# A change to a kernel

A Trainium2 kernel in raw Bass. Each change is traced through the code before it is run; then its result is given, and at the end why.

## The inputs

From the reference program:

~~~python
kernel_name = 'mk_flamingo_gated_d1_seqx_r4_68bb3c'
~~~

The reference program's inputs, by name, type and shape:

~~~text
x: float32 [16, 112, 512]
ctx_512: float32 [16, 375, 128]
g_xattn: float32 [1]
g_ffn: float32 [1]
L0_xattn_Wq: float32 [2048, 512]
L0_xattn_w_kc_q: float32 [16, 128, 384]
L0_xattn_w_kc_kv: float32 [16, 128, 128]
L0_xattn_W_qr: float32 [16, 384, 64]
L0_xattn_W_kr: float32 [16, 128, 64]
L0_xattn_Wo: float32 [512, 2048]
L0_ffn_gate_w: float32 [64, 512]
L0_ffn_gu_w: float32 [64, 256, 512]
L0_ffn_dp_w: float32 [64, 512, 128]
L0_ffn_sh_gate_w: float32 [128, 512]
L0_ffn_sh_up_w: float32 [128, 512]
L0_ffn_sh_down_w: float32 [512, 128]
L0_ffn_sh_gate1_w: float32 [1, 512]
~~~

## The kernel

This version passes the check below. Parts that the changes do not touch are left out, as marked.

~~~python
from contextlib import ExitStack
import numpy as np
import concourse.bass as bass
from concourse import mybir
F32 = mybir.dt.float32
F32R = mybir.dt.float32r
I32 = mybir.dt.int32
U32 = mybir.dt.uint32
ALU = mybir.AluOpType
ACT = mybir.ActivationFunctionType
AX_X = mybir.AxisListType.X
B, S, C = 16, 112, 512
L, D = 375, 128
H, K, Q, R = 16, 128, 384, 64
E, I, TOP = 64, 128, 8
# ... lines 16 to 23 stand in the diff
GT = GB * S
ROWS = H * S
RT = ROWS // P
TR = 96
MT = 3
CAP = TR * MT
# ... lines 30 to 34 left out
def rope_tables(length, dim):
    inv = (1.0 / np.float32(10000.0) ** (np.arange(0, dim, 2, dtype=np.float32) / np.float32(dim))).astype(np.float32)
    f = (np.arange(length, dtype=np.float32)[:, None] * inv[None, :]).astype(np.float32)
    sin = np.repeat(np.sin(f), 2, axis=-1).astype(np.float32)
    cos = np.repeat(np.cos(f), 2, axis=-1).astype(np.float32)
    return sin, cos
# ... lines 41 to 49 stand in the diff
    return {
        "c_cos_q": qt(cq), "c_sin_q": qt(sr), "c_cos_k": lt(ck), "c_sin_k": lt(skn),
        "c_ident": np.eye(P, dtype=np.float32),
        "c_before": tri,
        "c_ones": np.ones((S, P), np.float32),
        "c_expert": np.tile(np.arange(E, dtype=np.float32), (S, 1)),
        "c_token": np.ascontiguousarray(np.arange(B * S, dtype=np.float32).reshape(B, S).T),
        "c_minus_half": np.full((P, 1), -0.5, np.float32),
        "c_table": np.stack([B * S + np.arange(ENTRIES, dtype=np.float32) % CAP,
                             np.zeros(ENTRIES, np.float32)], axis=1),
        "c_expert_entries": np.tile(np.arange(E, dtype=np.float32) * CAP, (S, 1)),
# ... lines 61 to 68 stand in the diff
TURN_LAG, ATTEND_LAG = 4, 2
# ... lines 70 to 79 stand in the diff
NY = 2 * MT
GT_P, GT_R = STATIC // P, STATIC // TR
def between(g, slot):
    if g == 0:
        return []
    return [(step, (g - 1) * GB + i) for i in range(GB) for at, step in zip(SLOTS, STEPS) if 8 * i + at == slot]
def late_step(t):
    n = (t - HALF) // 2
    if t <= HALF or (t - HALF) % 2 == 0 or n >= 2 * len(STEPS):
        return None
    return STEPS[n % len(STEPS)], B - GB + n // len(STEPS)
# ... lines 91 to 99 stand in the diff
    g, t = n // (GB * RT), n % (GB * RT) + 2
    return "dve" if g == NG - 1 and HALF <= t else "pool"
# ... lines 102 to 116 left out
def build(nc, a, out):
    with ExitStack() as ctx:
        def kept(name, shape, dt=F32):
            return ctx.enter_context(nc.sbuf_tensor(name, shape, dt))
        def sem(name):
# ... lines 122 to 127 stand in the diff
        cos_q = kept("cos_q", [QW, QC, S])
        sin_q = kept("sin_q", [QW, QC, S])
        cos_k = kept("cos_k", [LP, LJ, D])
        sin_k = kept("sin_k", [LP, LJ, D])
        ident = kept("ident", [P, P])
        before = kept("before", [S, S])
        ones = kept("ones", [S, P])
        expert = kept("expert", [S, E])
# ... lines 136 to 148 left out
        wq = [sb(f"wq{i}", [P, CJ, K]) for i in range(NW)]
        wcq = [sb(f"wcq{i}", [K, Q]) for i in range(NW)]
        m_w = [sb(f"m_w{i}", [QW, QC, D]) for i in range(NW)]
        wq_s = [[sb(f"wq_s{i}{p}", [P, CJ, K], F32R) for p in "hl"] for i in range(2)]
        wcq_s = [[sb(f"wcq_s{i}{p}", [K, Q], F32R) for p in "hl"] for i in range(2)]
# ... lines 154 to 172 left out
        rank_sb = sb("rank_sb", [S, E])
        behind = sb("behind", [S, E])
        scratch_e = sb("scratch_e", [S, TOP, E])
        top = sb("top", [S, TOP])
        top_i = sb("top_i", [S, TOP], U32)
        pair = sb("pair", [S, 3, TOP])
# ... lines 179 to 190 left out
            q_sin = turn_sb("q_sin", [QW, QC, GT])
        prob = [sb(f"prob{i}", [P, L]) for i in range(NP)]
        prob_t = [[sb(f"prob_t{i}{p}", [LP, LJ, TB * P], F32R) for p in "hl"] for i in range(2)]
        with ExitStack() as fold:
# ... lines 195 to 199 left out
            folded = [fsb(f"folded{i}", [P, C]) for i in range(NF)]
# ... lines 201 to 228 left out
        s_fold_v, s_fold_a = sem("s_fold_v"), sem("s_fold_a")
        s_st = [sem(f"s_fold_st{i}") for i in range(NF)]
        s_wo = [sem(f"s_wo{i}") for i in range(NO)]
# ... lines 232 to 237 stand in the diff
        s_bn1, s_rs1, s_nm1 = sem("s_bn1"), sem("s_rs1"), sem("s_nm1")
        s_bn2, s_rs2, s_nm2 = sem("s_bn2"), sem("s_rs2"), sem("s_nm2")
        s_xt, s_xhi, s_xlow = sem("s_xt"), sem("s_xhi"), sem("s_xlow")
        s_wq_hi, s_wq_lo, s_wcq_hi, s_wcq_lo = sem("s_wq_hi"), sem("s_wq_lo"), sem("s_wcq_hi"), sem("s_wcq_lo")
        s_qp, s_hk_hi, s_hk_lo = sem("s_qp"), sem("s_hk_hi"), sem("s_hk_lo")
        s_ql, s_rope, s_radd = sem("s_ql"), sem("s_rope"), sem("s_radd")
# ... lines 244 to 250 left out
        s_x2tr, s_x2t, s_sh, s_sh_a, s_route = sem("s_x2tr"), sem("s_x2t"), sem("s_sh"), sem("s_sh_a"), sem("s_route")
# ... lines 252 to 287 left out
        def sync(sp):
            sp.dma_start(ident[:], a["c_ident"]).then_inc(s_first, 16)
            sp.dma_start(minus_half[:], a["c_minus_half"]).then_inc(s_first, 16)
            def load_x(b):
                if b >= NX:
# ... lines 293 to 307 stand in the diff
                    if n >= NW:
                        sp.wait_ge(s_qd, n - NW + 1)
                    sp.wait_ge(s_st[h % NF], 16 * (h // NF + 1))
                    sp.dma_start(m_w[n % NW][:], m_dram[h].rearrange("p (c d) -> p c d", d=D)).then_inc(s_mw_ld[n % NW], 16)
# ... lines 312 to 326 left out
            def finish(step, b):
                if step == "norm":
                    sp.wait_ge(s_nm2, b + 1)
                    sp.dma_start(xn2_dram[b * S:(b + 1) * S, :], xn2[:]).then_inc(s_xn2_st, 16)
                if step == "shared":
                    sp.wait_ge(s_route, NR * (b + 1))
                    sp.dma_start(out[b * S:(b + 1) * S, :], x_sb[b % NX][:]).then_inc(s_base_st[b % NX], 16)
# ... lines 334 to 339 left out
            for dst, src in ((cos_q, "c_cos_q"), (sin_q, "c_sin_q"), (cos_k, "c_cos_k"), (sin_k, "c_sin_k")):
                sp.dma_start(dst[:], a[src]).then_inc(s_const, 16)
# ... lines 342 to 345 left out
            for h in range(H):
                if h % 2:
# ... lines 348 to 354 stand in the diff
                load_wo(h)
# ... lines 356 to 359 left out
            for dst, src in ((before, "c_before"), (ones, "c_ones"), (expert, "c_expert"), (token, "c_token"),
                             (expert_entries, "c_expert_entries"), (expert_behind, "c_expert_behind"),
                             (token_w, "token_w"), (shared_out, "shared_out")):
                sp.dma_start(dst[:], a[src]).then_inc(s_late, 16)
            sp.dma_start(table, a["c_table"]).then_inc(s_zero, 16)
# ... lines 365 to 368 left out
                    load_v(p * H + h + NV)
# ... lines 370 to 378 stand in the diff
                        load_mw(g * H + h - 2 + NW)
                    for step, b in between(g, 2 * h + 1):
                        finish(step, b)
                for t in range(GB * RT + ALL_LAGS):
                    if g == NG - 1 and t == HALF:
                        passes(NG - 1)
                    if g == NG - 1 and late_step(t):
                        finish(*late_step(t))
                    if t < GB * RT:
                        b, i = g * GB + t // RT, t % RT
                        if i == 0 and b + GB < B:
                            load_x(b + GB)
# ... lines 391 to 397 left out
                sp.dma_start(w_dp[x % NE][:], a["w_dp"][x]).then_inc(s_ew[x % NE], 16)
# ... lines 399 to 406 stand in the diff
                finish(step, b)
            for step, b, _ in END:
                finish(step, b)
            wait_attention_over(sp)
            for rows, m in ((rows_p, P), (rows_r, TR)):
                sp.dma_start(rows[:].rearrange("n g m w -> n g (m w)"),
                             table[0:STATIC, :].rearrange("(g n m) w -> n g (m w)", g=2, m=m)).then_inc(s_index, 16)
# ... lines 414 to 427 left out
        def tensor(pe):
            def products(out_ap, weights, moving, first, last):
                (wh, wl), (mh, ml) = weights, moving
                pe.matmul(out_ap, wh, mh, start=first, stop=False)
                pe.matmul(out_ap, wh, ml, start=False, stop=False)
                return pe.matmul(out_ap, wl, mh, start=False, stop=last)
# ... lines 434 to 444 left out
            def turn_context(b):
# ... lines 446 to 450 left out
                elif b == B - GB + 1:
                    pe.wait_ge(s_route, NR * (B - GB))
# ... lines 453 to 457 left out
                    m = pe.transpose(bank[7][:, j * LP:(j + 1) * LP], kv_full[:, j, :], ident[0:LP, 0:LP])
# ... lines 459 to 465 stand in the diff
                    pe.wait_ge(s_xlow, (g + 1) * GB)
                    if g == 0:
                        pe.wait_ge(s_fold_a, H)
                        pe.wait_ge(s_fold_v, H)
                    else:
                        pe.wait_ge(s_exp, g * GB * RT)
                for j in range(CJ):
                    m = products(bank[0][:, 0:GT], [w[:, j, :] for w in wq_s[n % 2]],
                                 [x[:, j, :, :].rearrange("p b s -> p (b s)") for x in xn_t], j == 0, j == CJ - 1)
# ... lines 475 to 499 stand in the diff
                if t == 0:
# ... lines 501 to 507 left out
            def turn_tile(b, t):
                n = b * RT + t
                bk = 3 + n % 2
# ... lines 511 to 519 left out
            def attend(g, b, blk):
                n, width = b * NBK + blk, min(TB, RT - TB * blk) * P
                bk = 5 + n % 2
# ... lines 523 to 559 left out
            def finish(step, b, bk):
                if step == "turn":
                    pe.wait_ge(s_nm2, b + 1)
                    if b % GB == 0 and b < B - GB:
                        pe.wait_ge(s_x2, b + GB)
                    elif b == B - 2:
                        pe.wait_ge(s_x2, B)
                    elif b == B - GB:
                        pe.wait_ge(s_kt_lo, B - 1)
                    elif b < B - 1:
                        pe.wait_ge(s_route, NR * b)
                    else:
                        pe.wait_ge(s_x2t, b)
                    for j in range(CJ):
                        m = pe.transpose(bank[7][:, j * S:(j + 1) * S], xn2[:, j * P:(j + 1) * P], ident[0:S, 0:S])
# ... lines 575 to 589 stand in the diff
            for b in range(GB):
                turn_x(b)
            pe.wait_ge(s_fold_qr, 32)
            for h in range(H):
                bk = h % 8
                if h >= 8:
                    if h % 2:
                        pe.wait_ge(s_fold_v, (h - 8) // 2 + 1)
# ... lines 598 to 606 left out
            for h in range(H):
                bk = h % 8
# ... lines 609 to 615 left out
            for g in range(NG):
# ... lines 617 to 629 left out
                for t in range(GB * RT + ALL_LAGS):
                    if t < GB * RT:
                        score_tile(g, g * GB + t // RT, t % RT)
                    if g == NG - 1 and t == HALF:
                        project_out(NG - 1)
                    if g == NG - 1 and late_step(t):
                        finish(*late_step(t), 7)
                    if 0 <= t - TURN_LAG < GB * RT:
                        turn_tile(g * GB + (t - TURN_LAG) // RT, (t - TURN_LAG) % RT)
                    if attend_at(t):
                        b, blk = attend_at(t)
                        attend(g, g * GB + b, blk)
                    if t < GB * RT:
                        b, i = g * GB + t // RT, t % RT
                        if i == 7 and b + GB < B:
                            turn_x(b + GB)
                        if i == 11 and b + 1 < B:
                            turn_context(b + 1)
                project_out(g if g < NG - 1 else NG)
            for step, b in LATE_LEFT:
                finish(step, b, 7)
            for step, b, bk in END:
                finish(step, b, bk)
            wait_attention_over(pe)
            pe.matmul(bank[7][0:S, 0:E], ones[:, 0:S], count[:], start=True, stop=True).then_inc(s_total, 1)
# ... lines 655 to 665 left out
            def turn(x):
                for n in tiles_for(x):
                    bk = n % 3
# ... lines 669 to 720 left out
        def vector(dve):
# ... lines 722 to 740 left out
            def rope_context(b):
                hd = D // 2
                high, low = kv_r[b % 2]
# ... lines 744 to 752 left out
                dve.tensor_tensor(kv_full[:], kv_full[:], kv_tmp[:], ALU.add).then_inc(s_krope, 1)
# ... lines 754 to 756 left out
                dve.tensor_copy(high[:], kv_full[:]).then_inc(s_krope, 1)
                dve.wait_ge(s_krope, 6 * b + 5)
                dve.tensor_tensor(low[:], kv_full[:], high[:], ALU.subtract).then_inc(s_krope, 1)
            def turn_context(b):
# ... lines 761 to 787 stand in the diff
                dve.tensor_tensor(q_t[1][:, :, h, :], bank[5][:, 0:GT].rearrange("p (b s) -> p b s", b=GB),
                                  q_t[0][:, :, h, :], ALU.subtract).then_inc(s_qd_lo, 1)
            def score_tile(n):
# ... lines 791 to 794 left out
                dve.tensor_reduce(row_max[:, i:i + 1], bank[n % 3][:, 0:L], AX_X, ALU.max, negate=True).then_inc(s_max, 1)
# ... lines 796 to 808 left out
            def split_low(b, t):
                n = b * RT + t
                high, low = (p[:, :, (t % TB) * P:(t % TB + 1) * P] for p in prob_t[(b * NBK + t // TB) % 2])
# ... lines 812 to 848 left out
            def choose(b):
                at, lg = NR * b, logit[:, 0:E]
# ... lines 851 to 868 left out
                dve.tensor_copy(entry[b % 2][:, :, 0], token[:, b:b + 1].to_broadcast([S, TOP])).then_inc(s_route, 1)
            def place(b):
                at, ranks = NR * b, bank[7][0:S, 0:E]
                dve.wait_ge(s_sh, 4 * b + 2)
                dve.tensor_tensor(rank_sb[:], ranks, expert_entries[:], ALU.add).then_inc(s_route, 1)
                dve.scalar_tensor_tensor(behind[:], ranks, float(CAP), expert_behind[:], ALU.is_ge, ALU.mult)\
                   .then_inc(s_route, 1)
                dve.wait_ge(s_route, at + R_RANKED)
# ... lines 877 to 886 stand in the diff
                if step == "norm":
                    st = ln_stats[b % GB]
                    if b:
                        dve.wait_ge(s_xn2_st, 16 * b)
                        dve.wait_ge(s_x2tr, b)
                    dve.wait_ge(s_rs2, 2 * (b + 1))
                    dve.tensor_scalar(xn2[:], x_sb[b % NX][:], st[:, 6:7], st[:, 0:1], ALU.subtract, ALU.mult)\
                       .then_inc(s_nm2, 1)
                if step in ("router", "router out"):
                    router_out(b, bk)
                if step == "choose":
                    choose(b)
                if step == "place":
                    place(b)
                if step == "shared":
                    dve.wait_ge(s_sh, 4 * (b + 1))
                    dve.tensor_scalar(small[:, 1:2], small[:, 0:1], 1.0, 0.5, ALU.add, ALU.mult).then_inc(s_route, 1)
                    dve.wait_ge(s_route, at + R_POS + 1)
                    dve.tensor_tensor(small[:, 2:3], small[:, 1:2], tanh_g[0:S, 1:2], ALU.mult).then_inc(s_route, 1)
                    dve.wait_ge(s_route, at + R_POS + 2)
                    dve.scalar_tensor_tensor(x_sb[b % NX][:], bank[bk][0:S, :], small[:, 2:3], x_sb[b % NX][:],
                                             ALU.mult, ALU.add).then_inc(s_route, 1)
# ... lines 909 to 920 left out
            for h in range(1, H, 2):
# ... lines 922 to 928 stand in the diff
                dve.wait_ge(s_st[n % NF], 16 * (n // NF))
                dve.tensor_copy(folded[n % NF][:], bank[h % 8][:]).then_inc(s_fold_v, 1)
            turn_context(0)
# ... lines 932 to 938 stand in the diff
                    for step, b in between(g, 2 * h):
                        finish(step, b, 6)
# ... lines 941 to 946 left out
                for t in range(GB * RT + ALL_LAGS):
# ... lines 948 to 950 left out
                    if t < GB * RT:
                        score_tile(n)
                    if g == NG - 1 and t == HALF:
                        project_out(NG - 1)
                    if g == NG - 1 and late_step(t):
                        finish(*late_step(t), 7)
                    if attend_at(t - 1):
                        b, blk = attend_at(t - 1)
                        keep_context(g * GB + b, blk)
# ... lines 960 to 963 left out
                    if t < GB * RT:
# ... lines 965 to 970 left out
                        if b + GB < B:
# ... lines 972 to 975 left out
                            if i == 7:
                                turn_x(b + GB)
                project_out(g if g < NG - 1 else NG)
            for step, b in LATE_LEFT:
                finish(step, b, 7)
            for step, b, bk in END:
                finish(step, b, bk)
            wait_attention_over(dve)
            dve.wait_ge(s_total, 1)
            dve.tensor_reduce(total[:, 0:1], bank[7][0:S, 0:E], AX_X, ALU.max).then_inc(s_rounds, 1)
# ... lines 986 to 989 left out
            dve.tensor_scalar(total[:, 2:3], total[:, 1:2], ROUND, -ROUND, ALU.add, ALU.add).then_inc(s_rounds, 1)
# ... lines 991 to 999 left out
            def turn(x):
                for n in tiles_for(x):
                    high, low = (t[:, :, n % NXG * P:(n % NXG + 1) * P] for t in xg_t)
# ... lines 1003 to 1005 left out
            def split_expert(x):
                high, low = w_gu_s[x % 2]
                dve.wait_ge(s_ws_a, 2 * x + 1)
                dve.tensor_tensor(low[:], w_gu[x % NE][:], high[:], ALU.subtract).then_inc(s_ws_v, 1)
                high, low = w_dp_s[x % 3]
# ... lines 1011 to 1054 left out
        def scalar(act):
            def turn_x(b):
                act.wait_ge(s_xt, b + 1)
                if b >= GB:
                    act.wait_ge(s_qp, b // GB * H)
                act.activation(xn_t[0][:, :, b % GB, :], bank[7][:, 0:CJ * S].rearrange("p (j s) -> p j s", j=CJ),
                               ACT.Copy).then_inc(s_xhi, 1)
            def turn_context(b):
                act.wait_ge(s_kt, b + 1)
                if b >= 2:
# ... lines 1065 to 1080 stand in the diff
                    act.wait_ge(s_ql, QC * (n - 1))
                act.activation(q_hk[n % 2][0][:], bank[0][:, 0:GT], ACT.Copy).then_inc(s_hk_hi, 1)
# ... lines 1083 to 1092 left out
            def exponentials(n):
# ... lines 1094 to 1098 left out
                act.activation(prob[i][:], bank[n % 3][:, 0:L], ACT.Exp, bias=row_max[:, i:i + 1],
                               accum_out=row_sum[:, i:i + 1]).then_inc(s_exp, 1)
# ... lines 1101 to 1132 left out
            def finish(step, b, bk):
                if step == "turn":
                    act.wait_ge(s_x2tr, b + 1)
                    if b:
                        act.wait_ge(s_sh, 4 * (b - 1) + 1)
                    act.activation(xn2_t[:], bank[7][:, 0:CJ * S].rearrange("p (j s) -> p j s", j=CJ), ACT.Copy)\
                       .then_inc(s_x2t, 1)
                if step in ("router", "router out"):
                    router_out(b, bk)
                if step == "choose":
# ... lines 1143 to 1149 stand in the diff
            act.dma_start(wkr[:], a["w_kr"]).then_inc(s_fold_qr, 16)
# ... lines 1151 to 1154 left out
            for h in range(0, H, 2):
# ... lines 1156 to 1162 stand in the diff
                    act.wait_ge(s_fold, n + 1)
                    act.wait_ge(s_st[n % NF], 16 * (n // NF))
                    act.activation(folded[n % NF][:], bank[h % 8][:], ACT.Copy).then_inc(s_fold_a, 1)
                    act.wait_ge(s_fold_a, (H + h) // 2 + 1)
                else:
                    act.wait_ge(s_fold_v, (H + h) // 2 + 1)
                act.dma_start(v_dram[h], folded[n % NF][:]).then_inc(s_st[n % NF], 16)
            turn_context(0)
            for g in range(NG):
# ... lines 1172 to 1185 left out
                for t in range(GB * RT + ALL_LAGS):
                    n = g * GB * RT + t
                    if g == NG - 1 and t == HALF:
                        project_out(NG - 1)
                    if g == NG - 1 and late_step(t):
                        finish(*late_step(t), 7)
                    if attend_at(t - 1):
                        b, blk = attend_at(t - 1)
                        keep_context(g * GB + b, blk)
                    if 0 <= t - TURN_LAG < GB * RT:
# ... lines 1196 to 1200 left out
                    if t < GB * RT:
                        b, i = g * GB + t // RT, t % RT
                        if i == 7 and b + GB < B:
                            turn_x(b + GB)
                        if i == 11 and b + 1 < B:
                            turn_context(b + 1)
                project_out(g if g < NG - 1 else NG)
            for step, b in LATE_LEFT:
                finish(step, b, 7)
            for step, b, bk in END:
                finish(step, b, bk)
            wait_attention_over(act)
            def turn(x):
                for n in tiles_for(x):
# ... lines 1215 to 1217 left out
                    act.activation(xg_t[0][:, :, n % NXG * P:(n % NXG + 1) * P],
                                   bank[n % 3][:].rearrange("p (j t) -> p j t", j=CJ), ACT.Copy).then_inc(s_et_a, 1)
# ... lines 1220 to 1253 left out
            def body(eng, r, x):
# ... lines 1255 to 1260 left out
                eng.activation(y_sb[0][:], bank[6][0:TR, :], ACT.Copy, scale=l_entry[:, 1:2]).then_inc(lp["y"], 1)
            behind_loop(act, body)
        def gpsimd(pool):
            def spread(st, s_bn, s_rs, b):
                pool.wait_ge(s_bn, 2 * (b + 1))
                pool.tensor_scalar(st[:, 0:1], st[:, 7:8], EPS, None, ALU.add).then_inc(s_rs, 1)
# ... lines 1267 to 1280 stand in the diff
                if SCALED[n][0] == "pool":
                    pool.wait_ge(s_inv, n + 1)
                    pool.tensor_scalar(prob[i][:], prob[i][:], row_inv[:, i:i + 1], None, ALU.mult)\
# ... lines 1284 to 1287 left out
            def finish(step, b):
                half = {"scatter low": range(TOP // 2), "scatter high": range(TOP // 2, TOP)}.get(step, ())
                for k in half:
                    if k % (TOP // 2) == 0:
                        pool.wait_ge(s_route, NR * b + R_POS)
                        pool.wait_ge(s_zero, 48)
                    pool.indirect_dma_start(table, bass.IndirectOffsetOnAxis(ap=pos_i[b % 2][:, k:k + 1], axis=0),
                                            entry[b % 2][:, k, :], None).then_inc(s_tab[b % 2], 16)
# ... lines 1296 to 1298 left out
            split_wq(0)
# ... lines 1300 to 1305 stand in the diff
                    for step, b in between(g, 2 * h):
                        finish(step, b)
                    for step, b in between(g, 2 * h + 1):
                        finish(step, b)
                for t in range(GB * RT + ALL_LAGS):
                    if g == NG - 1 and t == HALF:
                        project_out(NG - 1)
                    if g == NG - 1 and late_step(t):
                        finish(*late_step(t))
                    if 0 <= t - 2 < GB * RT:
                        normalise(g * GB * RT + t - 2)
                    if t < GB * RT:
                        b, i = g * GB + t // RT, t % RT
                        if i == 2 and b + GB < B:
                            spread(ln_stats[GB], s_bn1, s_rs1, b + GB)
                project_out(g if g < NG - 1 else NG)
            for step, b in LATE_LEFT:
                finish(step, b)
            for step, b, _ in END:
                finish(step, b)
            wait_attention_over(pool)
            pool.wait_ge(s_index_v, 1)
# ... lines 1328 to 1334 left out
            def add(x):
# ... lines 1336 to 1374 left out
def lay_out(x, ctx_512, g_xattn, g_ffn, L0_xattn_Wq, L0_xattn_w_kc_q, L0_xattn_w_kc_kv, L0_xattn_W_qr, L0_xattn_W_kr,
            L0_xattn_Wo, L0_ffn_gate_w, L0_ffn_gu_w, L0_ffn_dp_w, L0_ffn_sh_gate_w, L0_ffn_sh_up_w, L0_ffn_sh_down_w,
            L0_ffn_sh_gate1_w):
    cut = lambda w: np.asarray(w).T.reshape(CJ, P, -1).transpose(1, 0, 2)
    arrays = {
        "x": np.asarray(x).reshape(B * S, C),
# ... lines 1381 to 1388 stand in the diff
        "token_w": cut(np.concatenate([np.asarray(w) for w in (L0_ffn_gate_w, L0_ffn_sh_gate1_w, L0_ffn_sh_gate_w,
                                                               L0_ffn_sh_up_w)])),
        "shared_out": np.asarray(L0_ffn_sh_down_w).T,
# ... lines 1392 to 1407 left out
~~~

## The check

Each version is built for the chip and then run in the instruction-level simulator with its race detector on. The run must end, and the outputs must be finite and agree with the reference within bounds. A version can fail by a data race, a semaphore race, a deadlock, NaN or inf, wrong values, a read of memory that it has not written, or a refusal by the build. The simulator fills memory that was never written with NaN and refuses most reads of bytes that still belong to an earlier tile.

## Change 1, to the kernel above

~~~diff
--- before.py
+++ after.py
@@ -16,8 +16,10 @@
 EPS = 1e-5
 P = 128
 CJ = C // P
-QC = 4
+QC = 3
 QW = Q // QC
+QH = Q // 2
+PERM = np.concatenate([np.arange(QW), QH + np.arange(QW), np.arange(QW, QH), QH + np.arange(QW, QH)])
 LJ, LP = 3, L // 3
 GB = 4
 NG = B // GB
@@ -41,9 +43,10 @@
 def shape_constants():
     sq, cq = rope_tables(S, Q)
     sk, ck = rope_tables(L, D)
-    half = Q // 2
-    sr = np.concatenate([-sq[:, :half], sq[:, half:]], axis=1)
+    sr = np.concatenate([-sq[:, :QH], sq[:, QH:]], axis=1)
     skn = np.concatenate([-sk[:, :D // 2], sk[:, D // 2:]], axis=1)
+    cq, sr = cq[:, PERM], sr[:, PERM]
+    sr[:, 2 * QW:] = np.concatenate([sr[:, -QW // 2:], sr[:, 2 * QW:-QW // 2]], axis=1)
     qt = lambda a: np.ascontiguousarray(a.T.reshape(QC, QW, S).transpose(1, 0, 2))
     lt = lambda a: np.ascontiguousarray(a.reshape(LJ, LP, D).transpose(1, 0, 2))
     tri = np.triu(np.ones((S, S), np.float32), 1)
@@ -61,8 +64,6 @@
         "c_expert_behind": np.tile(STATIC - CAP + np.arange(E, dtype=np.float32) * (ROUNDS * TR - CAP), (S, 1)),
         "c_pad_rows": np.zeros((CAP, C), np.float32),
     }
-ORDER = (0, 2, 1, 3)
-PLACE_OF = {c: i for i, c in enumerate(ORDER)}
 NQ = NG * H
 NBK = -(-RT // 4)
 TB = 4
@@ -70,10 +71,10 @@
 ALL_LAGS = TURN_LAG + ATTEND_LAG + 1
 HALF = GB // 2 * RT + ALL_LAGS
 PASSES = [tuple(range(g * GB, (g + 1) * GB)) for g in range(NG - 1)] + [(B - 4, B - 3), (B - 2, B - 1)]
-STEPS = ("norm", "turn", "router", "choose", "place", "shared", "scatter low", "scatter high")
-SLOTS = (1, 3, 5, 7, 7, 9, 9, 11)
-NR = 29
-R_LOGIT, R_VALUE, R_SHARED, R_MASK, R_SHIFT, R_RANKED, R_POS = 1, 2, 3, 7, 9, 15, 26
+STEPS = ("norm", "turn", "router", "choose", "rank", "place", "shared", "scatter low", "scatter high")
+SLOTS = (0, 1, 3, 4, 6, 7, 8, 9, 11)
+NR = 24
+R_LOGIT, R_VALUE, R_SHARED, R_MASK, R_SHIFT, R_RANKED, R_POS = 1, 2, 3, 7, 9, 15, 21
 NF, NO, NX, NW, NV, NP = 6, 4, 8, 2, 4, 4
 NE = 3
 NXG = RING * CAP // P
@@ -91,9 +92,12 @@
 LATE_LEFT = [(STEPS[n % len(STEPS)], B - GB + n // len(STEPS))
              for n in range((GB * RT + ALL_LAGS - HALF) // 2, 2 * len(STEPS))]
 B1, B2 = B - 2, B - 1
-END = ([(s, B1, 6) for s in STEPS[:3]] + [(s, B2, 5) for s in STEPS[:2]] + [(s, B1, 6) for s in STEPS[3:6]]
-       + [("router in", B2, 5)] + [(s, B1, 6) for s in STEPS[6:]] + [("router out", B2, 5)]
+END = ([(s, B1, 6) for s in STEPS[:3]] + [(s, B2, 5) for s in STEPS[:2]] + [(s, B1, 6) for s in STEPS[3:7]]
+       + [("router in", B2, 5)] + [(s, B1, 6) for s in STEPS[7:]] + [("router out", B2, 5)]
        + [(s, B2, 5) for s in STEPS[3:]])
+ROPES = 7
+def rope_done(m):
+    return ROPES * (m // QC) + (2, 4, 7)[m % QC]
 def scaled_by(n):
     if n % 2 == 0:
         return "act"
@@ -122,6 +126,8 @@
             return ctx.enter_context(nc.semaphore(name))
         bank = [ctx.enter_context(nc.psum_tensor(f"bank{i}", [P, 512], F32)) for i in range(8)]
         m_dram = nc.dram_tensor("m_dram", [H, QW, QC * D], F32).ap()
+        wq_dram = nc.dram_tensor("wq_dram", [H, 2, P, CJ, K], F32).ap()
+        wcq_dram = nc.dram_tensor("wcq_dram", [H, 2, K, Q], F32).ap()
         v_dram = nc.dram_tensor("v_dram", [H, D, C], F32).ap()
         xn2_dram = nc.dram_tensor("xn2_dram", [B * S + CAP, C], F32).ap()
         table = nc.dram_tensor("table", [ENTRIES, 2], F32).ap()
@@ -232,6 +238,8 @@
         s_x = [sem(f"s_x{i}") for i in range(NX)]
         s_wq_ld = [sem(f"s_wq_ld{i}") for i in range(NW)]
         s_wcq_ld = [sem(f"s_wcq_ld{i}") for i in range(NW)]
+        s_wq_st, s_wcq_st = sem("s_wq_st"), sem("s_wcq_st")
+        s_wq_in, s_wcq_in = [[sem(f"s_w{n}_in{i}") for i in range(2)] for n in ("q", "cq")]
         s_mw_ld = [sem(f"s_mw_ld{i}") for i in range(NW)]
         s_vl = [sem(f"s_vl{i}") for i in range(NV)]
         s_kv = sem("s_kv")
@@ -293,15 +301,41 @@
                     sp.wait_ge(s_base_st[b % NX], 16 * (b // NX))
                 sp.dma_start(x_sb[b % NX][:], a["x"][b * S:(b + 1) * S, :]).then_inc(s_x[b % NX], 16)
             def load_wq(n):
-                if n < NQ:
+                if n < H:
                     if n >= NW:
                         sp.wait_ge(s_wq_lo, n - NW + 1)
-                    sp.dma_start(wq[n % NW][:], a["w_q"][n % H]).then_inc(s_wq_ld[n % NW], 16)
+                    sp.dma_start(wq[n % NW][:], a["w_q"][n]).then_inc(s_wq_ld[n % NW], 16)
             def load_wcq(n):
-                if n < NQ:
+                if n < H:
                     if n >= NW:
                         sp.wait_ge(s_wcq_lo, n - NW + 1)
-                    sp.dma_start(wcq[n % NW][:], a["w_cq"][n % H]).then_inc(s_wcq_ld[n % NW], 16)
+                    sp.dma_start(wcq[n % NW][:], a["w_cq"][n]).then_inc(s_wcq_ld[n % NW], 16)
+            def store_wq(n):
+                if n < H:
+                    sp.wait_ge(s_wq_hi, n + 1)
+                    sp.wait_ge(s_wq_lo, n + 1)
+                    for p in range(2):
+                        sp.dma_start(wq_dram[n, p], wq_s[n % 2][p][:].bitcast(F32)).then_inc(s_wq_st, 16)
+            def store_wcq(n):
+                if n < H:
+                    sp.wait_ge(s_wcq_hi, n + 1)
+                    sp.wait_ge(s_wcq_lo, n + 1)
+                    for p in range(2):
+                        sp.dma_start(wcq_dram[n, p], wcq_s[n % 2][p][:].bitcast(F32)).then_inc(s_wcq_st, 16)
+            def reload_wq(n):
+                if H <= n < NQ:
+                    sp.wait_ge(s_qp, n - 1)
+                    if n == H:
+                        sp.wait_ge(s_wq_st, 32 * H)
+                    for p in range(2):
+                        sp.dma_start(wq_s[n % 2][p][:].bitcast(F32), wq_dram[n % H, p]).then_inc(s_wq_in[n % 2], 16)
+            def reload_wcq(n):
+                if H <= n < NQ:
+                    sp.wait_ge(s_ql, QC * (n - 1))
+                    if n == H:
+                        sp.wait_ge(s_wcq_st, 32 * H)
+                    for p in range(2):
+                        sp.dma_start(wcq_s[n % 2][p][:].bitcast(F32), wcq_dram[n % H, p]).then_inc(s_wcq_in[n % 2], 16)
             def load_mw(n):
                 if n < NQ:
                     h = n % H
@@ -348,7 +382,7 @@
                     sp.wait_ge(s_fold_v, h // 2 + 1)
                 else:
                     sp.wait_ge(s_fold_a, h // 2 + 1)
-                sp.dma_start(m_dram[h], folded[h % NF][0:QW, :]).then_inc(s_st[h % NF], 16)
+                sp.dma_start(m_dram[h], folded[h % NF][:, 0:QC * D]).then_inc(s_st[h % NF], 16)
             for n in range(NW):
                 load_mw(n)
             for h in range(NO, H):
@@ -370,9 +404,15 @@
             for g in range(NG):
                 for h in range(H + 2):
                     if h < H:
-                        if g * H + h + 1 < NQ:
-                            load_wq(g * H + h + 1 + NW)
-                        load_wcq(g * H + h + NW)
+                        n = g * H + h
+                        if h == 0 and g == 0:
+                            store_wq(0)
+                        store_wq(n + 1)
+                        load_wq(n + 1 + NW)
+                        reload_wq(n + 1)
+                        store_wcq(n)
+                        load_wcq(n + NW)
+                        reload_wcq(n + 1)
                     for step, b in between(g, 2 * h):
                         finish(step, b)
                     if h >= 2:
@@ -399,8 +439,8 @@
             sp.wait_ge(s_qp, NQ)
             sp.wait_ge(s_ql, QC * NQ)
             sp.wait_ge(s_qd, NQ)
-            sp.wait_ge(s_wq_lo, NQ)
-            sp.wait_ge(s_wcq_lo, NQ)
+            sp.wait_ge(s_wq_lo, H)
+            sp.wait_ge(s_wcq_lo, H)
             for x in range(NE):
                 load_expert(x)
             for step, b in LATE_LEFT:
@@ -459,7 +499,11 @@
                 m.then_inc(s_kt, 1)
             def project(g, h):
                 n = g * H + h
-                pe.wait_ge(s_wq_lo, n + 1)
+                if g:
+                    pe.wait_ge(s_wq_in[n % 2], 32 * ((n - H) // 2 + 1))
+                else:
+                    pe.wait_ge(s_wq_hi, n + 1)
+                    pe.wait_ge(s_wq_lo, n + 1)
                 if h:
                     pe.wait_ge(s_hk_lo, n)
                 else:
@@ -475,25 +519,30 @@
                 m.then_inc(s_qp, 1)
             def latent(g, h):
                 n = g * H + h
-                pe.wait_ge(s_wcq_lo, n + 1)
+                if g:
+                    pe.wait_ge(s_wcq_in[n % 2], 32 * ((n - H) // 2 + 1))
+                else:
+                    pe.wait_ge(s_wcq_hi, n + 1)
+                    pe.wait_ge(s_wcq_lo, n + 1)
                 pe.wait_ge(s_hk_lo, n + 1)
                 if h == 0 and g:
                     pe.wait_ge(s_pt_lo, g * GB * RT)
                     pe.wait_ge(s_x2, g * GB)
-                for i, c in enumerate(ORDER):
-                    if h:
-                        pe.wait_ge(s_rope, 8 * (n - 1) + 2 * (i + 1))
-                    products(bank[1 + c][0:QW, 0:GT], [w[:, c * QW:(c + 1) * QW] for w in wcq_s[n % 2]],
+                for c in range(QC):
+                    m = QC * n + c
+                    if m >= 4:
+                        pe.wait_ge(s_rope, rope_done(m - 4))
+                    products(bank[1 + m % 4][0:QW, 0:GT], [w[:, c * QW:(c + 1) * QW] for w in wcq_s[n % 2]],
                              [x[:] for x in q_hk[h % 2]], True, True).then_inc(s_ql, 1)
             def to_context(g, h):
                 n = g * H + h
                 pe.wait_ge(s_mw_ld[n % NW], 16 * (n // NW + 1))
                 if h:
                     pe.wait_ge(s_qd_lo, n)
-                for i, c in enumerate(ORDER):
-                    pe.wait_ge(s_radd, QC * n + i + 1)
+                for c in range(QC):
+                    pe.wait_ge(s_radd, QC * n + c + 1)
                     m = pe.matmul(bank[5][:, 0:GT], m_w[n % NW][:, c, :], q_rope[h % 2][:, c, :],
-                                  start=(i == 0), stop=(i == QC - 1))
+                                  start=(c == 0), stop=(c == QC - 1))
                 m.then_inc(s_qd, 1)
             def score_tile(g, b, t):
                 n = b * RT + t
@@ -575,15 +624,16 @@
                     m.then_inc(s_x2tr, 1)
                 if step in ("router", "router in"):
                     router_in(b, bk)
-                if step == "choose":
+                if step == "rank":
                     pe.wait_ge(s_route, NR * b + R_MASK)
                     if b == B - 2:
                         pe.wait_ge(s_x2t, B)
                     pe.matmul(bank[7][0:S, 0:E], before[:], mask[:], start=True, stop=False)
                     pe.matmul(bank[7][0:S, 0:E], ones[:, 0:S], count[:], start=False, stop=True).then_inc(s_sh, 1)
-                if step == "shared":
+                if step == ("place" if bk == 7 else "rank"):
                     pe.wait_ge(s_route, NR * b + (R_RANKED if bk == 7 else R_SHARED))
                     pe.transpose(bank[bk][:, 0:S], sh_w[:], ident[0:S, 0:S]).then_inc(s_sh, 1)
+                if step == "place":
                     pe.wait_ge(s_sh_a, 4 * (b + 1))
                     pe.matmul(bank[bk][0:S, :], sh_wt[:], shared_out[:], start=True, stop=True).then_inc(s_sh, 1)
             pe.wait_ge(s_first, 32)
@@ -761,27 +811,27 @@
                 high, low = kv_t[b % 2]
                 dve.wait_ge(s_kt_hi, b + 1)
                 dve.tensor_tensor(low[:, 0:L], bank[7][:, 0:L], high[:, 0:L], ALU.subtract).then_inc(s_kt_lo, 1)
-            def split_wcq(n):
-                high, low = wcq_s[n % 2]
-                dve.wait_ge(s_wcq_hi, n + 1)
-                dve.tensor_tensor(low[:], wcq[n % NW][:], high[:], ALU.subtract).then_inc(s_wcq_lo, 1)
             def project(n):
                 high, low = q_hk[n % 2]
                 dve.wait_ge(s_hk_hi, n + 1)
                 dve.tensor_tensor(low[:], bank[0][:, 0:GT], high[:], ALU.subtract).then_inc(s_hk_lo, 1)
             def latent(n):
-                for i, c in enumerate(ORDER):
-                    other = (c + QC // 2) % QC
-                    dve.wait_ge(s_ql, QC * n + i + 1)
+                rope, half = q_rope[n % 2], QW // 2
+                for c in range(QC):
+                    m = QC * n + c
+                    other = (1, 0, 2)[c]
+                    dve.wait_ge(s_ql, m + 1)
                     if n >= 2:
                         dve.wait_ge(s_qd, n - 1)
                     if n >= 1:
-                        dve.wait_ge(s_radd, QC * (n - 1) + PLACE_OF[other] + 1)
-                    src = bank[1 + c][0:QW, 0:GT].rearrange("p (b s) -> p b s", b=GB)
-                    for dst, tab, to in ((q_rope[n % 2], cos_q, c), (q_sin, sin_q, other)):
-                        dve.tensor_tensor(dst[:, to, :].rearrange("p (b s) -> p b s", b=GB), src,
-                                          tab[:, to, :].unsqueeze(1).to_broadcast([QW, GB, S]), ALU.mult)\
-                           .then_inc(s_rope, 1)
+                        dve.wait_ge(s_radd, QC * (n - 1) + other + 1)
+                    src = bank[1 + m % 4][:, 0:GT].rearrange("p (b s) -> p b s", b=GB)
+                    dve.tensor_tensor(rope[:, c, :].rearrange("p (b s) -> p b s", b=GB), src,
+                                      cos_q[:, c, :].unsqueeze(1).to_broadcast([QW, GB, S]), ALU.mult).then_inc(s_rope, 1)
+                    for at, to, size in ((0, 0, QW),) if c < 2 else ((0, half, half), (half, 0, half)):
+                        table = sin_q[at:at + size, other, :].unsqueeze(1).to_broadcast([size, GB, S])
+                        dve.tensor_tensor(q_sin[to:to + size, other, :].rearrange("p (b s) -> p b s", b=GB),
+                                          src[at:at + size], table, ALU.mult).then_inc(s_rope, 1)
             def to_context(n):
                 h = n % H
                 dve.wait_ge(s_qd_hi, n + 1)
@@ -877,10 +927,15 @@
                 dve.tensor_tensor(rank_sb[:], rank_sb[:], behind[:], ALU.add).then_inc(s_route, 1)
                 dve.wait_ge(s_route, at + 16)
                 dve.tensor_tensor(count[:], count[:], mask[:], ALU.add).then_inc(s_route, 1)
-                for k in range(TOP):
-                    dve.scalar_tensor_tensor(scratch_e[:, k, :], expert[:], pair[:, 0, k:k + 1], rank_sb[:], ALU.is_equal,
-                                             ALU.mult, accum_out=pair[:, 2, k:k + 1]).then_inc(s_route, 1)
-                dve.wait_ge(s_route, at + 25)
+                each = [S, TOP, E]
+                dve.tensor_tensor(scratch_e[:], expert[:].unsqueeze(1).to_broadcast(each),
+                                  pair[:, 0, :].unsqueeze(2).to_broadcast(each), ALU.is_equal).then_inc(s_route, 1)
+                dve.wait_ge(s_route, at + 18)
+                dve.tensor_tensor(scratch_e[:], scratch_e[:], rank_sb[:].unsqueeze(1).to_broadcast(each), ALU.mult)\
+                   .then_inc(s_route, 1)
+                dve.wait_ge(s_route, at + 19)
+                dve.tensor_reduce(pair[:, 2, :], scratch_e[:], AX_X, ALU.add).then_inc(s_route, 1)
+                dve.wait_ge(s_route, at + 20)
                 dve.tensor_copy(pos_i[b % 2][:], pair[:, 2, :]).then_inc(s_route, 1)
             def finish(step, b, bk):
                 at = NR * b
@@ -922,7 +977,7 @@
                 dve.wait_ge(s_fold, h + 1)
                 if h >= NF:
                     dve.wait_ge(s_st[h % NF], 16 * (h // NF))
-                dve.tensor_copy(folded[h % NF][0:QW, :], bank[h % 8][0:QW, :]).then_inc(s_fold_v, 1)
+                dve.tensor_copy(folded[h % NF][:, 0:QC * D], bank[h % 8][:, 0:QC * D]).then_inc(s_fold_v, 1)
             for h in range(1, H, 2):
                 n = H + h
                 dve.wait_ge(s_fold, n + 1)
@@ -932,7 +987,6 @@
             for g in range(NG):
                 for h in range(H + 2):
                     if h < H:
-                        split_wcq(g * H + h)
                         project(g * H + h)
                     if 1 <= h <= H:
                         latent(g * H + h - 1)
@@ -1065,16 +1119,19 @@
                     act.wait_ge(s_score, RT * (b - 1))
                 act.activation(kv_t[b % 2][0][:, 0:L], bank[7][:, 0:L], ACT.Copy).then_inc(s_kt_hi, 1)
             def split_wq(n):
-                if n < NQ:
+                if n < H:
                     act.wait_ge(s_wq_ld[n % NW], 16 * (n // NW + 1))
                     if n >= 2:
                         act.wait_ge(s_qp, n - 1)
+                        act.wait_ge(s_wq_st, 32 * (n - 1))
                     act.activation(wq_s[n % 2][0][:], wq[n % NW][:], ACT.Copy).then_inc(s_wq_hi, 1)
             def split_wcq(n):
-                act.wait_ge(s_wcq_ld[n % NW], 16 * (n // NW + 1))
-                if n >= 2:
-                    act.wait_ge(s_ql, QC * (n - 1))
-                act.activation(wcq_s[n % 2][0][:], wcq[n % NW][:], ACT.Copy).then_inc(s_wcq_hi, 1)
+                if n < H:
+                    act.wait_ge(s_wcq_ld[n % NW], 16 * (n // NW + 1))
+                    if n >= 2:
+                        act.wait_ge(s_ql, QC * (n - 1))
+                        act.wait_ge(s_wcq_st, 32 * (n - 1))
+                    act.activation(wcq_s[n % 2][0][:], wcq[n % NW][:], ACT.Copy).then_inc(s_wcq_hi, 1)
             def project(n):
                 act.wait_ge(s_qp, n + 1)
                 if n >= 2:
@@ -1143,7 +1200,7 @@
                     act.wait_ge(s_route, NR * b + R_SHIFT)
                     act.activation(pair[:, 1, :], top[:], ACT.Exp, bias=small[:, 3:4], accum_out=small[:, 4:5])\
                        .then_inc(s_sh_a, 1)
-                if step == "shared":
+                if step == ("place" if bk == 7 else "rank"):
                     act.wait_ge(s_sh, 4 * b + 3)
                     act.activation(sh_wt[:], bank[bk][:, 0:S], ACT.Copy).then_inc(s_sh_a, 1)
             act.dma_start(wqr[:], a["w_qr"]).then_inc(s_fold_qr, 16)
@@ -1156,7 +1213,7 @@
                 act.wait_ge(s_fold, h + 1)
                 if h >= NF:
                     act.wait_ge(s_st[h % NF], 16 * (h // NF))
-                act.activation(folded[h % NF][0:QW, :], bank[h % 8][0:QW, :], ACT.Copy).then_inc(s_fold_a, 1)
+                act.activation(folded[h % NF][:, 0:QC * D], bank[h % 8][:, 0:QC * D], ACT.Copy).then_inc(s_fold_a, 1)
             for h in range(H):
                 n = H + h
                 if h % 2 == 0:
@@ -1267,14 +1324,19 @@
                 pool.wait_ge(s_rs, 2 * b + 1)
                 pool.tensor_tensor(st[:, 0:1], st[:, 0:1], minus_half[0:S, :], ALU.pow).then_inc(s_rs, 1)
             def split_wq(n):
-                if n < NQ:
+                if n < H:
                     high, low = wq_s[n % 2]
                     pool.wait_ge(s_wq_hi, n + 1)
                     pool.tensor_tensor(low[:], wq[n % NW][:], high[:], ALU.subtract).then_inc(s_wq_lo, 1)
+            def split_wcq(n):
+                if n < H:
+                    high, low = wcq_s[n % 2]
+                    pool.wait_ge(s_wcq_hi, n + 1)
+                    pool.tensor_tensor(low[:], wcq[n % NW][:], high[:], ALU.subtract).then_inc(s_wcq_lo, 1)
             def latent(n):
                 o = q_rope[n % 2]
-                for i, c in enumerate(ORDER):
-                    pool.wait_ge(s_rope, 8 * n + (4 if i < 2 else 8))
+                for c in range(QC):
+                    pool.wait_ge(s_rope, ROPES * n + (4, 4, 7)[c])
                     pool.tensor_tensor(o[:, c, :], o[:, c, :], q_sin[:, c, :], ALU.add).then_inc(s_radd, 1)
             def normalise(n):
                 i = n % NP
@@ -1300,6 +1362,7 @@
             for g in range(NG):
                 for h in range(H + 2):
                     if h < H:
+                        split_wcq(g * H + h)
                         split_wq(g * H + h + 1)
                     if 1 <= h <= H:
                         latent(g * H + h - 1)
@@ -1381,8 +1444,8 @@
         "ctx": np.asarray(ctx_512),
         "g_xattn": np.asarray(g_xattn), "g_ffn": np.asarray(g_ffn),
         "w_q": np.asarray(L0_xattn_Wq).reshape(H, K, CJ, P).transpose(0, 3, 2, 1),
-        "w_cq": np.asarray(L0_xattn_w_kc_q),
-        "w_qr": np.asarray(L0_xattn_W_qr).transpose(2, 0, 1),
+        "w_cq": np.asarray(L0_xattn_w_kc_q)[:, :, PERM],
+        "w_qr": np.asarray(L0_xattn_W_qr).transpose(2, 0, 1)[:, :, PERM],
         "w_kr": np.asarray(L0_xattn_W_kr).transpose(2, 0, 1),
         "w_kv": np.asarray(L0_xattn_w_kc_kv).transpose(1, 0, 2),
         "w_o": np.asarray(L0_xattn_Wo).reshape(C, H, K).transpose(1, 2, 0),
~~~

### Trace

1. Hunks in order.
 - Constants: `QC` 4→3, so `QW` 96→128; `QH` and `PERM` added.
 - `shape_constants`: cos and sin columns permuted, last sine chunk swapped by halves.
 - `ORDER` and `PLACE_OF` removed.
 - `STEPS` gains "rank"; `SLOTS`, `NR` 29→24, `R_POS` 26→21, `END`, `rope_done` follow.
 - DRAM `wq_dram`, `wcq_dram`; semaphores `s_wq_st`, `s_wcq_st`, `s_wq_in`, `s_wcq_in`.
 - Sync: loads only for n < 16, stores of the split weights, reloads later; `m_dram` store shape; final waits.
 - Tensor: waits in `project`/`latent`, banks `1 + m % 4`, `to_context` order, "rank"/"place" split.
 - Vector: `split_wcq` removed, `latent` rewritten, `place` shortened, fold copy shape.
 - Scalar: splits limited to n < H with store waits; `sh_wt` copy moves; fold copy shape.
 - Gpsimd: `split_wcq` added, `latent` waits; `lay_out` permutes weights.

2. Permutation. `PERM` gives chunk 0 = dims 0..127, chunk 1 = 192..319, chunk 2 = 128..191 then 320..383. The rotation partner is 192 away, so chunks 0 and 1 swap, and chunk 2 swaps halves. For c=2 the first piece writes `q_sin[64:128]` from `src[0:64]` times `sin_q[0:64, 2]`. `-QW // 2` is -64, and the swap puts the sines of 320..383 in rows 0..63. That is the sine wanted for output rows 64..127. The other piece matches in the same way. `w_cq`, `w_qr`, cos and sin all carry `PERM`, so the dot product stays consistent. The fold matmuls are left out.

3. Operands of the new rope. `src` is PSUM and `table` is SBUF, so one PSUM input only. Both inputs start at 0 or 64, and the write goes to SBUF. The hang rule in the Trainium skill's VectorE page needs two SBUF tensor inputs, so it does not apply.

4. Rope counts. Per head there are 2+2+3 = 7 increments. `rope_done(0)` = 2, `(1)` = 4, `(2)` = 7, `(3)` = 9. Bank `1 + m % 4` at m=4 waits `rope_done(0)` = 2, the last read of bank 1. At m=47 it waits `rope_done(43)` = 7·14+4 = 102, head 14 chunk 1. Pool waits 4, 4, 7: `q_sin` chunk 0 is written by increment 4, chunk 1 by increment 2 (with its cosine product at 3) and chunk 2 by 7. Reuse of `q_sin[other]` waits `QC * (n - 1) + other + 1`, the pool add of that chunk. These close.

5. Route counts. After the wait at 15 come the rank add 16 and count 17; then is_equal 18, mult 19, reduce 20, copy 21 = `R_POS`; shared gives 22, 23, 24 = `NR`. The reduce over `[S, TOP, E]` along X yields `[S, TOP]`, which fits `pair[:, 2, :]`. One nonzero term per row gives the same value as the old accumulations.

6. "rank" and "place". `s_sh` per batch: router 1, ranks 2, transpose 3, shared product 4. With bank 6 the transpose follows the ranks after `R_SHARED`; with bank 7 it comes in "place" after `R_RANKED` = 15, once both rank reads are done. Scalar copies `sh_wt` in the matching step and waits 4b+3. No circular wait appears: vector "place" needs only 4b+2, issued in "rank". Slot 8·3+11 = 35 equals 2·17+1, so no step falls out.

7. Late steps. `RT` = 14, `HALF` = 35, 63 trips. n runs 0..13 in the loop, then `LATE_LEFT` has 14..17: place, shared and both scatters of batch 13. Does turn(14) overwrite bank 7 before shared(13) has read it? Tensor now meets `s_x2` B earlier than that shared step. It also waits `s_nm2` 15, incremented by the norm that vector issues behind shared(13). The Trainium skill's PSUM page calls the VectorE queue strict FIFO, and the norm follows the shared step there, so this hazard looks covered.

8. Reloads. At trip 15 sync runs `store_wq(16)` as a no-op, then `reload_wq(16)` with waits `s_qp` 15 and `s_wq_st` 512. Stores 0..15 give 16·32 = 512, the complete total. Slot 0 was last read by project(14), count 15. `reload_wcq(16)` waits `s_ql` 45 and `s_wcq_st` 512 after `store_wcq(15)`. Tensor waits `s_wq_in[0]` 32 for n=16 and 64 for n=18, and the reload of 18 waits `s_qp` 17, after tensor has consumed 16. The two reloads sharing one semaphore are both counted before the next pair, so these waits are exact.

9. Stores against the next split. Each store sends two DMAs: `.then_inc(s_wq_st, 16)` for p = 0, 1. Before overwriting the high part, scalar does `act.wait_ge(s_wq_st, 32 * (n - 1))`. At n=2 this is 32, meant as both DMAs of store 0, which read `wq_s[0]`. Can store 1 increment before store 0 is complete? Sync issues `store_wq(0)` and then `store_wq(1)`; the latter waits only `s_wq_hi` 2 and `s_wq_lo` 2. Those come from splits of head 1 into slot 1, and `split_wq(1)` has no store wait since n < 2. Nothing waits for store 0. Four DMAs may be in flight on one semaphore, up to 64 in total, and 32 can be made from parts of stores 0 and 1.

10. Does another wait separate them? `split_wq(2)` also waits `s_qp` 1, a tensor read of slot 0, and `s_wq_ld[0]` 32, a load. `load_wq(3)` waits `s_wq_lo`. None depends on completion of the store. In the middle, n=8: the wait is 224 for stores 0..6; store 7 waits `s_wq_hi` 8, whose split waited 192, stores 0..5 at most. Store 6 and store 7 can overlap again. At n=15 the wait is 448, for stores 0..13.

11. Does queue order save it? The Trainium skill's DMA page says completion is not FIFO per issuing engine, and that two DMAs in flight sharing a semaphore can let a wait pass before the earlier one has landed. The rest of the kernel uses a semaphore per slot, such as `s_wq_ld[n % NW]` and `s_st[n % NF]`. `s_wcq_st` is also one semaphore: `store_wcq(1)` waits only `s_wcq_hi` and `s_wcq_lo` 2, while `split_wcq(2)` waits 32. The memory consequence would be a write to `wq_s[0][0]` beside a DMA still reading it.

12. Remaining places. `q_rope`, cos, sin and `m_w` rows do not grow; the DRAM shapes fit `[P, CJ, K]` and `[K, Q]`, with `bitcast(F32)` avoiding a cast. Pool has no PSUM operand. Stores at trip n need splits n+1, whose own store wait reaches only n-1, issued earlier, so no cycle is visible; the scalar loop's lines are left out.

13. Weighing. Values, counts and reloads hold. At n=2, `s_wq_st` does not identify which store has completed. The ambiguous wait comes before the data race it would permit, so a semaphore race is the forecast.

Verdict before the run: it fails with a semaphore race (chance of passing: 12 in 100).

### Result

The version failed with a semaphore race.

~~~text
SemaphoreRace: Activation (I-17559) waits for semaphore $133 s_wq_st >= 32, which can be met by SP (I-156) (incremented it to 16), SP (I-157) (incremented it to 32) and also by SP (I-160) (incremented it to 48), SP (I-161) (incremented it to 64): on hardware the wait may pass after either.
~~~

## Trying a fix

Step 9 found it: Activation's wait for 32 belongs to `split_wq(2)`; SP's I-156 and I-157 are store 0, I-160 and I-161 store 1. Each store must wait for its predecessor. `s_wcq_st` gets this too; ordering the stores adds no semaphore.

~~~diff
--- before.py
+++ after.py
@@ -315,4 +315,6 @@
                     sp.wait_ge(s_wq_hi, n + 1)
                     sp.wait_ge(s_wq_lo, n + 1)
+                    if n:
+                        sp.wait_ge(s_wq_st, 32 * n)
                     for p in range(2):
                         sp.dma_start(wq_dram[n, p], wq_s[n % 2][p][:].bitcast(F32)).then_inc(s_wq_st, 16)
@@ -321,4 +323,6 @@
                     sp.wait_ge(s_wcq_hi, n + 1)
                     sp.wait_ge(s_wcq_lo, n + 1)
+                    if n:
+                        sp.wait_ge(s_wcq_st, 32 * n)
                     for p in range(2):
                         sp.dma_start(wcq_dram[n, p], wcq_s[n % 2][p][:].bitcast(F32)).then_inc(s_wcq_st, 16)
~~~

Store n now starts after 32 * n, the full count of stores 0 to n-1. A split's wait for 32 * (n - 1) counts stores 0 to n-2, and store n-1 is ordered after those increments. The totals stay 512 for the reloads. The new waits depend only on DMAs already issued, so they add no cycle. A second fault in the rope or late steps, or in the left-out lines, remains the main risk. Chance of passing: 80 in 100.

The patched version deadlocked.

~~~text
DeadlockException: Deadlock detected!
simulate(): machine quiescent with 22 timeline(s) still parked — deadlock:
  core 0 I-1145: parked on SemWait { wait: SyncWait { sync_type: semaphore, id: 186, ant_name: Some("s_v_lo"), wait_mode: sem_ge_imm, wait_value: Some(67), wait_reg: None }, receive_overhead_ns: 0 }
  core 0 I-15954: parked on SemWait { wait: SyncWait { sync_type: semaphore, id: 185, ant_name: Some("s_v_hi"), wait_mode: sem_ge_imm, wait_value: Some(67), wait_reg: None }, receive_overhead_ns: 7 }
  core 0 I-15956: parked on DeviceAcquire { device: Engine { engine: DVE, component: WAIT_STAGE }, role: OTHER, parts: DeviceParts { mask: 65535, mode: 0 } }
  core 0 I-15958: parked on DeviceAcquire { device: Engine { engine: DVE, component: WAIT_STAGE }, role: OTHER, parts: DeviceParts { mask: 65535, mode: 0 } }
[cut]
~~~

### A second try, on top of the first

The store race is gone; the deadlock it hid now shows. `s_v_hi` and `s_v_lo` await 67, likely head 2 of the last pass (64 earlier), in `project_out(NG)`. Two splits ran, so tensor likely stands at the pass's start and frees neither slot. Trips 36 to 62 give 14 late steps. With eight `STEPS`, number 13 was "shared" of batch 13; with nine, it is "rank", so "place" and "shared" fall into `LATE_LEFT`, behind that pass. A left-out wait there likely needs batch 13's routing. The added "rank" set it off. A repair must finish "shared" by trip 62. Packing only steps 12 to 15 into trips 59 to 62 leaves earlier steps where they stood around `turn_context(15)` at trip 39. `LATE_LEFT` keeps the two scatters.

~~~diff
--- before.py
+++ after.py
@@ -86,10 +86,11 @@
     return [(step, (g - 1) * GB + i) for i in range(GB) for at, step in zip(SLOTS, STEPS) if 8 * i + at == slot]
 def late_step(t):
-    n = (t - HALF) // 2
-    if t <= HALF or (t - HALF) % 2 == 0 or n >= 2 * len(STEPS):
+    u = t - HALF
+    n = u // 2 if u < 24 else u - 12
+    if u <= 0 or (u < 24 and u % 2 == 0) or n >= 2 * len(STEPS):
         return None
     return STEPS[n % len(STEPS)], B - GB + n // len(STEPS)
 LATE_LEFT = [(STEPS[n % len(STEPS)], B - GB + n // len(STEPS))
-             for n in range((GB * RT + ALL_LAGS - HALF) // 2, 2 * len(STEPS))]
+             for n in range(GB * RT + ALL_LAGS - HALF - 12, 2 * len(STEPS))]
 B1, B2 = B - 2, B - 1
 END = ([(s, B1, 6) for s in STEPS[:3]] + [(s, B2, 5) for s in STEPS[:2]] + [(s, B1, 6) for s in STEPS[3:7]]
~~~

Steps 0 to 11 keep trips 36 to 58; 12 to 15 take 59 to 62, and `LATE_LEFT` starts at 63 - 35 - 12 = 16. "shared" of batch 13 returns to trip 62, its place before the change. All engines use the same order, and the packed steps wait only on earlier or same-trip steps. The risk is that tensor's unseen wait is another one, or that a later fault in the final steps remains. Chance of passing: 77 in 100.

The patched version passed the check.

The patched version passed, so the race and the deadlock are gone in the simulator; it was not run on a chip. Running each store after its predecessor's full count cures the race but adds more order than needed: stores from the two slots no longer overlap, and the sync queue waits. `s_wcq_st` is ordered too, though no run tested that hunk alone. Packing the late steps worked, but the tensor wait it releases is left out and remains a guess, and the second try's sentence that a repair must finish "shared" by trip 62 rests on that guess.

## Why change 1 failed

For the race, the rule is the one of step 11: DMA engines finish independently, so a later DMA's increments can fill a count before an earlier DMA has landed. An increment outside the count is safe when ordered after the wait or after the counted increments; store 1 was ordered after neither. Before the change nothing was stored from these slots. Their reads by tensor were ordered by `s_qp` and `s_ql`.

The cause of the deadlock is inferred, because the lines of `project_out` are left out. A wait cannot pass if the step it waits for needs an instruction that stands behind that wait in the same engine's program. The added "rank" pushed "place" and "shared" of batch 13 behind the final pass.

A chip could be harmed by the race: ScalarE may overwrite `wq_s[0][0]`, and Pool then `wq_s[0][1]`, while store 0 still reads them. `wq_dram[0]` could then hold some of head 2's weights for the later reload (not run).

The trace in hindsight. The forecast was right. Steps 9 to 11 decided it and hold for stores 0 and 1: two stores in flight, no other wait that separates them, and the completion rule. The message confirms the `s_wq_st` pair; it says nothing of the `s_wcq_st` twin of step 11, which the patched version also orders.

The race hid a deadlock that the trace missed. Step 7 listed "place" and "shared" of batch 13 in `LATE_LEFT`, but asked only whether bank 7 is overwritten, not what `project_out(NG)` ahead of them might await. Step 6's "No circular wait appears" looked at the steps among themselves and is too wide for the program as a whole. The patched version passes with both steps back inside the loop, which fits that reading; the wait itself is in left-out lines.

To carry over. When a change adds DMA stores from a two-slot buffer, check whether the next slot's store can be issued before the earlier one is waited for; if so, and if no other wait separates them, a cumulative wait on one shared semaphore below the total issued does not identify the earlier store. When it also adds a step to a fixed schedule, check which steps spill past the end and what stands ahead of them there.
